# A change to a kernel

A Trainium2 kernel in raw Bass. Each change is traced through the code before it is run; then its result is given, and at the end why.

## The inputs

The reference program's inputs, by name, type and shape:

~~~text
x: float32 [2, 512, 512]
ctx_2048: float32 [2, 1024, 512]
mask_BxS2_bk0: bool [2, 1024]
mask_BxS2_ff1: float32 [2, 1024]
L0_attn_Wq: float32 [512, 512]
L0_attn_Wk: float32 [512, 512]
L0_attn_Wv: float32 [512, 512]
L0_attn_Wo: float32 [512, 512]
L0_ffn_gate_weight: float32 [16, 512]
L0_ffn_e_score_correction_bias: float32 [16]
L0_ffn_gate_proj: float32 [16, 352, 512]
L0_ffn_up_proj: float32 [16, 352, 512]
L0_ffn_down_proj: float32 [16, 512, 352]
L0_ffn_shared_gate_w: float32 [704, 512]
L0_ffn_shared_up_w: float32 [704, 512]
L0_ffn_shared_down_w: float32 [512, 704]
L1_attn_w_in: float32 [3072, 512]
L1_attn_w_out: float32 [512, 2048]
L1_attn_rms_w: float32 [512]
L1_xattn_Wq: float32 [512, 512]
L1_xattn_bq: float32 [512]
L1_xattn_Wk: float32 [512, 512]
L1_xattn_bk: float32 [512]
L1_xattn_Wv: float32 [512, 512]
L1_xattn_bv: float32 [512]
L1_xattn_Wqf: float32 [64, 32]
L1_xattn_Wkf: float32 [64, 32]
L1_xattn_Wo: float32 [512, 512]
L1_xattn_bo: float32 [512]
L1_ffn_w_shared1: float32 [512, 352]
L1_ffn_w_shared2: float32 [352, 512]
L1_ffn_w1: float32 [8, 512, 352]
L1_ffn_w2: float32 [8, 352, 512]
L1_ffn_w_router: float32 [512, 8]
~~~

## The kernel

This version passes the check below. Parts that the changes do not touch are left out, as marked.

~~~python
from contextlib import ExitStack
import concourse.bass as bass
from concourse import mybir
F32 = mybir.dt.float32
F32R = mybir.dt.float32r
BF16 = mybir.dt.bfloat16
I32 = mybir.dt.int32
U8 = mybir.dt.uint8
ALU = mybir.AluOpType
ACT = mybir.ActivationFunctionType
AX = mybir.AxisListType
P = 128
B, T, D = 2, 512, 512
NTOK = B * T
NT = NTOK // P
TT = T // P
KD = D // P
SC = 1024
CT = SC // P
# ... lines 20 to 25 left out
class Signal:
    def __init__(self, sem):
        self.sem, self.value, self.by, self.planned, self.raised = sem, {}, {}, 0, {}
    def plan(self, key, by=1):
        assert key not in self.value, key
        self.planned += by
        self.value[key], self.by[key] = self.planned, by
    def after(self, *key):
        return self.sem, self.value[key]
    def up(self, *key):
        step = 16 if self.by[key] >= 16 else 1
        self.raised[key] = self.raised.get(key, 0) + step
        assert self.raised[key] <= self.by[key], key
        return self.sem, step
class Chain:
    def __init__(self, sem):
        self.sem, self.n = sem, 0
    def up(self):
        self.n += 1
        return self.sem, 1
    def now(self):
        return self.sem, self.n
class Kernel:
    def __init__(self, nc, t, ctx):
        self.nc, self.t, self.ctx = nc, t, ctx
        self.pe, self.act, self.dve, self.pool, self.sp = nc.tensor, nc.scalar, nc.vector, nc.gpsimd, nc.sync
        self.signals = {}
        self.d = Chain(ctx.enter_context(nc.semaphore("dve_chain")))
        self.g = Chain(ctx.enter_context(nc.semaphore("pool_chain")))
        self.bank = [ctx.enter_context(nc.psum_tensor(f"bank{i}", [P, 512], F32)) for i in range(8)]
    def event(self, name, stage=""):
# ... lines 57 to 62 left out
        self.ones, self.earlier = self.sb("ones", [P], BF16), self.sb("earlier", [P], BF16)
        self.upto, self.full, self.number = self.sb("upto", [16, 16]), self.sb("full", [7]), self.sb("number", [64])
# ... lines 65 to 102 left out
    def sb(self, name, shape, dt=F32, scope=None):
        return (scope or self.ctx).enter_context(self.nc.sbuf_tensor(name, [P] + list(shape), dt))
# ... lines 105 to 111 left out
def low_part(dve, lo, src, hi, scale=None, bias=None):
    hi = hi.bitcast(F32)
    if bias is not None:
        return dve.scalar_tensor_tensor(out=lo, in0=src, scalar=bias, in1=hi, op0=ALU.add, op1=ALU.subtract)
    if scale is not None:
        return dve.scalar_tensor_tensor(out=lo, in0=src, scalar=scale, in1=hi, op0=ALU.mult, op1=ALU.subtract)
    return dve.tensor_tensor(lo, src, hi, ALU.subtract)
class Norm:
    def __init__(self, k, name, sb, y=None, rms=None, banks=None):
        self.k, self.name, self.rms, self.banks = k, name, rms, banks or [i % 4 for i in range(NT)]
        n, self.roots = NT, 1 if rms is None else 2
        self.stats, self.moments, self.var = k.stats, sb("moments", [n]), sb("var", [self.roots * n])
        self.inverse, self.u = sb("inv", [self.roots * n]), sb("u", [self.roots * n])
        self.inv = self.inverse[:, (self.roots - 1) * n:]
        self.y = [sb(f"y{i}", [D])[:, :] for i in range(4)] if y is None else y
        self.slots = min(n, len(self.y))
        self.s_y, self.s_t, self.s_hi, self.s_lo = (k.event(f"n_{x}") for x in ("y", "t", "hi", "lo"))
        self.s_shift, self.s_x, self.s_w = k.event("shift", "n"), k.event("moved", "n"), k.event("rms", "n")
        for i in range(n):
            for s in (self.s_y, self.s_t, self.s_hi, self.s_lo):
                s.plan((name, i))
        if rms is not None:
            self.w, self.ln, self.shift = sb("w", [KD]), sb("ln", [n]), sb("shift", [n])
            self.s_shift.plan((name,))
            self.s_x.plan((name,))
            self.s_w.plan((name,), 16)
# ... lines 138 to 155 left out
    def centre(self, i):
        e, X = self.k.dve, self.k.X
# ... lines 158 to 245 left out
    def act(self, meanwhile=lambda: None, then=lambda i: None):
        meanwhile()
        for i in range(NT):
            self.act_tile(i)
            then(i)
# ... lines 251 to 259 left out
    def pe(self, then=None):
# ... lines 261 to 277 left out
    def pool_tile(self, i):
        e, X = self.k.pool, self.k.X
# ... lines 280 to 285 left out
class Attention:
# ... lines 287 to 293 left out
    def __init__(self, k, name, w_qkv, w_out, heads, qtiles, hd, rotary=None, rms=None):
# ... lines 295 to 298 left out
        sb = lambda nm, shape, dt=F32: k.sb(f"{name}_{nm}", shape, dt, s)
        self.kt, self.vt, self.wt = qtiles, qtiles + 1, qtiles + 2
        self.WH, self.WL = sb("WH", [2 * qtiles + 2, KD, P], F32R), sb("WL", [2 * qtiles + 2, KD, P], F32R)
        self.raw = sb("raw", [2, KD, P])
# ... lines 303 to 311 left out
        self.PH, self.PL = [PHL[:, i, :] for i in range(2)], [PHL[:, 2 + i, :] for i in range(2)]
        self.top, self.total, self.inv = (sb(x, [self.SLOTS, 4]) for x in ("top", "total", "inv"))
# ... lines 314 to 317 left out
        self.norm = Norm(k, name, lambda nm, shape: sb(f"n_{nm}", shape),
                         [self.E[i][:, a * D:(a + 1) * D] for i in range(self.SLOTS) for a in range(2)], rms)
        self.head_rows = [(h, slice(h * hd, h * hd + hd)) for h in range(heads)]
        self.queries = [qtiles - 1] + list(range(qtiles - 1))
# ... lines 322 to 370 left out
    def plan(self):
        k, N = self.k, self.name
        sig = lambda x: k.event(x, "a")
# ... lines 374 to 377 left out
        self.s_proj, self.s_vt, self.s_s, self.s_tp, self.s_av, self.s_out = map(sig, (
            "proj", "vt", "s", "tp", "av", "out"))
        self.s_whi, self.s_hi, self.s_vev, self.s_vhi, self.s_ex, self.s_phi, self.s_ohi, self.s_rhi = map(
            sig, ("whi", "hi", "vev", "vhi", "ex", "phi", "ohi", "rhi"))
# ... lines 382 to 401 left out
        freed, ring, self.staged = [[], []], 0, {}
# ... lines 403 to 462 left out
        up, dn = slice(0, hd), slice(hd, P)
# ... lines 464 to 471 left out
        e, N = self.k.sp, self.name
# ... lines 473 to 517 left out
    def pool(self, entry):
        e, N = self.k.pool, self.name
# ... lines 520 to 528 left out
        last = self.causal[:, T - P:T]
# ... lines 530 to 557 left out
        e, N = self.k.pool, self.name
# ... lines 559 to 562 left out
        e, N = self.k.act, self.name
# ... lines 564 to 603 left out
        e, N = self.k.act, self.name
# ... lines 605 to 613 left out
        e, N = self.k.act, self.name
# ... lines 615 to 620 left out
        e, N = self.k.act, self.name
# ... lines 622 to 648 left out
    def dve(self, entry, loaded=None):
        e, N, X = self.k.dve, self.name, self.k.X
# ... lines 651 to 701 left out
        e, N, s = self.k.dve, self.name, self.slot[x]
# ... lines 703 to 708 left out
    def _dve_fill(self, m):
        e, N, X = self.k.dve, self.name, self.k.X
# ... lines 711 to 739 left out
        e, N = self.k.pe, self.name
        if entry is not None:
            e.wait_ge(*entry)
        emptied = {}
# ... lines 744 to 759 left out
        e, N, Q = self.k.pe, self.name, self.qtiles
# ... lines 761 to 798 left out
    def _pe_scores(self, m, emptied):
        e, N = self.k.pe, self.name
# ... lines 801 to 806 left out
        for ci, chunk in enumerate(self.CHUNKS):
# ... lines 808 to 811 left out
            for i, off in chunk:
                w = P * (i + 1)
                qs, ks = slice(b * T + i * P, b * T + i * P + P), slice(b * T, b * T + w)
# ... lines 815 to 823 left out
        e, N, sl = self.k.pe, self.name, m % self.SLOTS
# ... lines 825 to 839 left out
        e, N = self.k.pe, self.name
# ... lines 841 to 861 left out
class Memory:
    HALF = CT // 2
    def __init__(self, k, ctxT, ctx_rows, mask):
        self.k, self.ctxT, self.rows, self.mask = k, ctxT, ctx_rows, mask
        self.scale = float(D) ** -0.5
        self.scope = s = ExitStack()
        sb = lambda nm, shape, dt=F32: k.sb(f"m_{nm}", shape, dt, s)
# ... lines 869 to 872 left out
        self.mb, self.valid, self.ones = sb("mb", [B, SC], BF16), sb("valid", [B]), sb("ones", [P], BF16)
        self.E = [sb(f"E{i}", [SC]) for i in range(2)]
        self.PH, self.PL = [sb(f"PH{i}", [SC], F32R) for i in range(2)], [sb(f"PL{i}", [SC], F32R) for i in range(2)]
        self.top, self.total = sb("top", [NT, 2]), sb("total", [NT, 2])
        self.nb, self.inv = sb("nb", [NT]), sb("inv", [NT])
        self.norm = Norm(k, "m", lambda nm, shape: sb(f"n_{nm}", shape), banks=list(range(NT)))
        sig = lambda x: k.event(x, "m")
        self.s_mask, self.s_c0, self.s_c1, self.s_r = map(sig, ("mask", "c0", "c1", "r"))
        self.s_ones, self.s_mf, self.s_mb, self.s_clo_pool, self.s_rlo_pool = map(
            sig, ("ones", "mf", "mb", "clo_pool", "rlo_pool"))
        self.s_valid, self.s_clo_dve, self.s_rlo_dve = map(sig, ("valid", "clo_dve", "rlo"))
        self.s_chi, self.s_rhi, self.s_phi, self.s_ex = map(sig, ("chi", "rhi", "phi", "ex"))
        self.s_s, self.s_tp, self.s_out = map(sig, ("s", "tp", "out"))
# ... lines 886 to 948 left out
        for kk in which:
# ... lines 950 to 955 left out
    def act(self, entry):
        e = self.k.act
        e.wait_ge(*entry)
        self._context_high(0)
        for i in range(TT):
            self.norm.act_tile(i)
        self._rows_high(0)
        for i in range(TT, NT):
            self.norm.act_tile(i)
        for n in range(NT + 2):
            if n == TT:
                self._context_high(1)
            if 1 <= n <= NT:
                i = n - 1
                for h in range(2):
                    e.wait_ge(*self.s_tp.after(i, h))
                    if i >= 2:
                        e.wait_ge(*self.s_out.after(i - 2))
                    e.activation(self.PH[i % 2][:, h * 512:h * 512 + 512], self.k.bank[4 + h][:, :], ACT.Copy).then_inc(
                        *self.s_phi.up(i, h))
            if n == TT + 1:
                self._rows_high(1)
            if n < NT:
                e.wait_ge(*self.s_nb.after(n))
                if n >= 2:
                    e.wait_ge(*self.s_tp.after(n - 2, 1))
                for h in range(2):
                    e.activation(self.E[n % 2][:, h * 512:h * 512 + 512], self.k.bank[(2 * n + h) % 4][:, :], ACT.Exp,
                                 bias=self.nb[:, n:n + 1], scale=self.scale,
                                 accum_out=self.total[:, n, h:h + 1]).then_inc(*self.s_ex.up(n, h))
# ... lines 986 to 989 left out
        for kk in range(KD):
# ... lines 991 to 1055 left out
    def _dve_add(self, i):
        e, X = self.k.dve, self.k.X
# ... lines 1058 to 1073 left out
        emptied = {}
# ... lines 1075 to 1088 left out
    def _pe_out(self, i, emptied):
        e, b, bk = self.k.pe, i // TT, 6 + i % 2
        if i % TT == 0:
            e.wait_ge(*self.s_rlo_pool.after(b, CT - 2))
            e.wait_ge(*self.s_rlo_dve.after(b, CT - 1))
# ... lines 1094 to 1096 left out
        product(e, self.k.bank[bk][:, :], [(self.PH[i % 2][:, c * P:(c + 1) * P], self.PL[i % 2][:, c * P:(c + 1) * P])
                                           for c in range(CT)],
                [(self.RH[:, c, :], self.RL[:, c, :]) for c in range(CT)]).then_inc(*self.s_out.up(i))
        emptied[bk] = self.s_x.after(i)
# ... lines 1101 to 1111 left out
    def _pe_scores(self, i, emptied):
        e, b, ts = self.k.pe, i // TT, slice(i * P, i * P + P)
        if i % TT == 0:
            e.wait_ge(*self.s_clo_pool.after(b, KD - 1))
            if b == 1:
                e.wait_ge(*self.s_clo_dve.after(b, 2))
        for h in range(2):
# ... lines 1119 to 1121 left out
            product(e, self.k.bank[bk][:, :], [(self.k.YH[:, kk, ts], self.k.YL[:, kk, ts]) for kk in range(KD)],
                    [(self.CH[:, kk, a], self.CL[:, kk, a]) for kk in range(KD)], last=False)
            if i % TT == 0 and h == 0:
                e.wait_ge(*self.s_mb.after(b))
# ... lines 1126 to 1138 stand in the diff
        sb = lambda nm, shape, dt=F32: k.sb(f"{name}_{nm}", shape, dt, s)
        self.sb = sb
# ... lines 1141 to 1147 stand in the diff
        spare = [raw[:, a:a + D] for a in range(0, KD * cols - D + 1, D)] + [self.draw[:, c, :] for c in range(3)]
        self.back = [self.rows, spare + [sb(f"back{i}", [D])[:, :] for i in range(len(spare), NT)]]
        xb, ob = sb("xb", [self.XB * D]), sb("ob", [self.OB * D])
        self.xb, self.ob = ([x[:, i * D:(i + 1) * D] for i in range(n)] for x, n in ((xb, self.XB), (ob, self.OB)))
        self.scratch, self.taken = {"early": xb, "late": ob}, {"early": 0, "late": 0}
        self.XH, self.XL = sb("XH", [KD, P], F32R), sb("XL", [KD, P], F32R)
        self.gate = sb("gate", [INNER])
        self.HH, self.HL = sb("HH", [3, P], F32R), sb("HL", [3, P], F32R)
        self.rw, self.RH, self.RL = sb("rw", [KD, R]), sb("rh", [KD, R], F32R), sb("rl", [KD, R], F32R)
        self.bs, self.sc, self.den = sb("bs", [R]), sb("sc", [NT, R]), sb("den", [NT])
        self.chosen = sb("chosen", [NT + 1, R], BF16)
        self.idx = sb("idx", [top, NT], mybir.dt.uint32)
        self.wj = sb("wj", [top, NT])
        self.owner, self.ends = sb("owner", [64], mybir.dt.int32), sb("ends", [R + top], mybir.dt.int32)
        self.norm = Norm(k, name, lambda nm, shape: sb(f"n_{nm}", shape), self.rows)
        self.steps = [("shared", 0, i) for i in range(NT)] + [("routed", None, i) for i in range(self.NR)] + [
            ("shared", x, i) for x in range(1, shared) for i in range(NT)]
        self.first, self.last = NT, NT + self.NR - 1
        self.groups = 4 if bias is not None else 1
        self.experts = [0] + [shared + g * (R // self.groups) + x for x in range(R // self.groups)
                              for g in range(self.groups)] + list(range(1, shared))
        self.plan()
# ... lines 1170 to 1173 left out
        at = self.taken[where]
# ... lines 1175 to 1180 left out
    def banked(self, bank, at, shape):
        n = 1
        for x in shape:
            n *= x
        a = self.k.bank[bank][:, at:at + n]
        return a if len(shape) == 1 else a.rearrange("p (a b) -> p a b", b=shape[1])
    def out_bank(self, n):
        return 6 if n < self.first else 6 + n % 2
    def in_turn(self, a):
        return a.rearrange("p t (g s) -> p t s g", g=self.groups)
    def turns(self, a):
        return a.rearrange("p t (s g) -> p t s g", g=self.groups)
    def plan(self):
        k, N = self.k, self.name
        sig = lambda x: k.event(x, "f")
        self.s_router, self.s_bias = sig("router"), sig("bias")
# ... lines 1197 to 1208 stand in the diff
        self.s_across, self.s_turned = sig("across"), sig("turned")
        self.s_logits, self.s_pos, self.s_xt, self.s_g, self.s_u, self.s_ht, self.s_out = map(
            sig, ("logits", "pos", "xt", "g", "u", "ht", "out"))
# ... lines 1212 to 1216 left out
        for s_ in (self.s_rhi, self.s_rlo, self.s_logits, self.s_prob, self.s_chosen, self.s_pos, self.s_place,
                   self.s_owner, self.s_ends):
            s_.plan((N,))
# ... lines 1220 to 1232 stand in the diff
        for w in range(self.UB + 1, W + 1):
            self.s_passed.plan((N, w))
        for j in range(self.top):
            self.s_passed.plan((N, "choice", j))
# ... lines 1237 to 1256 left out
        self.adds = [(j, i) for j, b in ([(2, 0), (3, 0), (2, 1), (4, 0), (3, 1), (5, 0), (4, 1), (5, 1)] if self.ahead
                                         else [(j, b) for j in range(self.top) for b in range(B)])
                     for i in range(b * TT, b * TT + TT)]
        for j, i in self.adds:
# ... lines 1261 to 1269 stand in the diff
        e.dma_start(self.rw[:, :, :], self.router.rearrange("(k p) n -> p k n", p=P)).then_inc(*self.s_router.up(N))
        if self.bias is not None:
            e.dma_start(self.bs[:, :], self.bias.rearrange("(a n) -> a n", a=1).broadcast_to([P, self.R])).then_inc(
# ... lines 1273 to 1290 left out
    def _stored(self, i):
        e, N = self.k.sp, self.name
        e.wait_ge(*self.s_kept[i % self.OB].after(N, i))
# ... lines 1294 to 1308 stand in the diff
        m.then_inc(*self.s_dlo.up(N, 0))
        self._load_down(1)
        for w in (1, 2):
            self._up(w)
            self._down(w)
        for j in range(self.top):
            e.wait_ge(*self.s_idx.after(N, j))
            if j == 0:
                e.wait_ge(*self.k.s_cleared.after())
            for i in range(NT):
                e.indirect_dma_start(out=self.k.table[0:self.NR * P, :],
                                     out_offset=bass.IndirectOffsetOnAxis(ap=self.idx[:, j, i:i + 1], axis=0),
                                     in_=self.rows[i], in_offset=None).then_inc(*self.s_sent[j].up(N))
# ... lines 1322 to 1325 left out
        for w in range(4, W + 1):
# ... lines 1327 to 1331 left out
            e.sem_inc(*self.s_passed.up(N, w))
# ... lines 1333 to 1337 left out
        for j in range(2):
            self._choice_stored(j)
            if j:
                e.wait_ge(*self.s_ulo.after(N, W - 1))
# ... lines 1342 to 1358 left out
    def _choice_stored(self, j):
        e, reg = self.k.pool, self.k.pool_registers[4]
# ... lines 1361 to 1365 left out
        for reg, x in zip(to, loaded):
            e.reg_alu(reg, x, 1, ALU.max)
    def _pool_add(self, j, i):
        e, X, row, g = self.k.pool, self.k.X, self.back[j % 2][i], self.k.g
# ... lines 1370 to 1381 left out
    def halves(self):
        return (slice(0, P), slice(0, 2)), (slice(0, 96), slice(2, 3))
    def _load_up(self, w):
        e, N = self.k.pool, self.name
        if w:
            e.wait_ge(*self.s_ulo.after(N, w - 1))
        e.dma_start(self.uraw[:, :, :], self.w_up[self.experts[w]]).then_inc(*self.s_up.up(N, w))
    def _down_low(self, w, half):
        (ps, ks), b = half, self.down_buffer(w)
        return low_part(self.k.pool, self.DL[ps, b, ks, :], self.draw[ps, ks, :], self.DH[ps, b, ks, :])
    def _load_down(self, w):
        e, N, x = self.k.pool, self.name, self.experts[w]
        if w:
            e.wait_ge(*self.s_dlo.after(N, w - 1))
        e.dma_start(self.draw[:, 0:2, :], self.w_down[x, 0:256, :].rearrange("(k p) n -> p k n", p=P)).then_inc(
            *self.s_down.up(N, w))
        e.dma_start(self.draw[0:96, 2, :], self.w_down[x, 256:INNER, :]).then_inc(*self.s_down.up(N, w))
    def _up(self, w):
        e, N, b = self.k.pool, self.name, self.buffer(w)
        e.wait_ge(*self.s_up.after(N, w))
        e.tensor_copy(self.UH[:, b, :, :], self.uraw[:, :, :]).then_inc(*self.s_uhi.up(N, w))
        e.wait_ge(*self.s_uhi.after(N, w))
        low_part(e, self.UL[:, b, :, :], self.uraw[:, :, :], self.UH[:, b, :, :]).then_inc(*self.s_ulo.up(N, w))
        if w + 1 < len(self.experts):
            self._load_up(w + 1)
    def _down(self, w):
        e, N, b = self.k.pool, self.name, self.down_buffer(w)
        e.wait_ge(*self.s_down.after(N, w))
        for ps, ks in self.halves():
            m = e.tensor_copy(self.DH[ps, b, ks, :], self.draw[ps, ks, :])
        m.then_inc(*self.s_dhi.up(N, w))
        e.wait_ge(*self.s_dhi.after(N, w))
        for half in self.halves():
            m = self._down_low(w, half)
        m.then_inc(*self.s_dlo.up(N, w))
        if w + 1 < len(self.experts):
            self._load_down(w + 1)
    def act(self, entry):
        e, N, bank = self.k.act, self.name, self.k.bank
# ... lines 1421 to 1427 stand in the diff
            e.activation(self.sc[:, :, :], self._logits(), ACT.Sigmoid).then_inc(*self.s_prob.up(N))
        else:
            e.wait_ge(*self.s_shifted.after(N))
            e.activation(self.sc[:, :, :], self.sc[:, :, :], ACT.Exp).then_inc(*self.s_prob.up(N))
        for n in range(len(self.steps)):
            if n == self.first:
                self._act_rows(0)
            e.wait_ge(*self.s_g.after(N, n))
            if n >= 1:
                e.wait_ge(*self.s_ht.after(N, n - 1))
            e.activation(self.gate[:, :], bank[2 + n % 2][:, 0:INNER], ACT.Silu).then_inc(*self.s_gate.up(N, n))
            if self.first <= n < self.last:
                self._act_rows(n + 1 - self.first)
            e.wait_ge(*self.s_ht.after(N, n))
            if n >= 1:
                e.wait_ge(*self.s_out.after(N, n - 1))
            for ps, cs, src in self._transposed():
                m = e.activation(self.HH[ps, cs, :], src, ACT.Copy)
            m.then_inc(*self.s_hthi.up(N, n))
    def _act_logits(self, b):
        e, N = self.k.act, self.name
        e.wait_ge(*self.s_across.after(N, b))
        e.activation(self.ob[b][0:self.R, :], self.k.bank[4 + b][0:self.R, :], ACT.Copy).then_inc(*self.s_turned.up(N, b))
    def _act_rows(self, i):
        e, N = self.k.act, self.name
        e.wait_ge(*self.s_xt.after(N, i))
        if i >= 1:
# ... lines 1455 to 1471 stand in the diff
    def _logits(self):
        return self.k.bank[7][:, 0:NT * self.R].rearrange("p (t r) -> p t r", r=self.R)
    def dve(self, entry):
        e, N, X, bank = self.k.dve, self.name, self.k.X, self.k.bank
        e.wait_ge(*entry)
        e.wait_ge(*self.s_rhi.after(N))
        low_part(e, self.RL[:, :, :], self.rw[:, :, :], self.RH[:, :, :]).then_inc(*self.s_rlo.up(N))
        e.memset(self.chosen[:, NT, :], 0.0).then_inc(*self.k.d.up())
        self.norm.dve()
# ... lines 1481 to 1488 stand in the diff
                self._dve_rows(0)
            if n < len(self.steps) and self.gated:
# ... lines 1491 to 1500 left out
            if n < len(self.steps):
                e.wait_ge(*self.s_hthi.after(N, n))
                for ps, cs, src in self._transposed():
                    m = low_part(e, self.HL[ps, cs, :], src, self.HH[ps, cs, :])
                m.then_inc(*self.s_htlo.up(N, n))
            if n < NT:
                self._some(routing, 200 if n == NT - 1 else 10 if self.gated else 7)
# ... lines 1508 to 1517 stand in the diff
        for _ in range(n):
            next(steps, None)
    def _dve_rows(self, i):
        e, N = self.k.dve, self.name
# ... lines 1522 to 1524 left out
    def _evict(self, n):
        e, N, X = self.k.dve, self.name, self.k.X
        kind, x, i = self.steps[n]
        e.wait_ge(*self.s_out.after(N, n))
        if kind == "shared":
            if i in self.x_last:
                e.wait_ge(*self.x_last[i])
            e.tensor_tensor(X[:, i, :], self.k.bank[self.out_bank(n)][:, :], X[:, i, :], ALU.add).then_inc(*self.s_ev.up(N, n))
# ... lines 1533 to 1537 left out
    def _add(self, j, i):
        e, N, X = self.k.dve, self.name, self.k.X
# ... lines 1540 to 1547 left out
    def _ranks(self, v, same, before, ge, top):
# ... lines 1549 to 1564 left out
        e.tensor_scalar(before, before, 0.5 - top, None, ALU.is_ge).then_inc(*d.up())
# ... lines 1566 to 1571 left out
    def _largest(self, v, above):
        e, d, R, top = self.k.dve, self.k.d, self.R, self.top
        best, nth, both = self.banked(0, 384, [NT, 8]), self.banked(7, 256, [NT, R]), self.banked(7, 384, [NT, R])
        of, equal = self.scratched("of", "early", [NT]), self.scratched("equal", "early", [NT, R])
        each = lambda a: a.rearrange("p (t a) -> p t a", a=1).broadcast_to([P, NT, R])
        e.wait_ge(*d.now())
        for i in range(NT):
            e.max(out=best[:, i, :], in_=v[:, i, :]).then_inc(*d.up())
            yield
        least = best[:, :, top - 1:top].broadcast_to([P, NT, R])
        e.wait_ge(*d.now())
        e.tensor_tensor(above, v, least, ALU.is_gt).then_inc(*d.up())
        yield
        e.tensor_tensor(equal, v, least, ALU.is_equal).then_inc(*d.up())
        yield
        e.wait_ge(*d.now())
        e.tensor_reduce(of, above, AX.X, ALU.add).then_inc(*d.up())
        yield
        self._sums(nth, equal)
        yield
        e.wait_ge(*d.now())
        e.tensor_tensor(nth, nth, each(of), ALU.add).then_inc(*d.up())
        yield
        e.wait_ge(*d.now())
# ... lines 1596 to 1604 stand in the diff
        late = lambda name, shape: self.scratched(name, "late", shape)
# ... lines 1606 to 1612 stand in the diff
        e.memset(self.go[:, :, 0:1], 0.0).then_inc(*d.up())
        yield
        kept = self.taken["early"]
        if self.bias is not None:
            G, TOPG, factor = self.groups, 2, 2.5
            S_ = R // G
            bs, cb, gb = self.banked(0, 144, [R]), self.banked(0, 160, [NT, R]), self.banked(0, 288, [NT, G])
            ch, pair, gs = early("ch", [NT, R]), early("pair", [NT * G, 6]), early("gs", [NT, G])
            gt, before = early("gt", [NT * G, S_]), self.banked(0, 320, [NT, G])
            ge = [early(f"ge{i}", [NT, G]) for i in range(2)]
# ... lines 1623 to 1629 stand in the diff
                                ALU.add).then_inc(*d.up())
                yield
            flat = lambda a: a.rearrange("p t (g s) -> p (t g) s", g=G)
# ... lines 1633 to 1639 left out
            for to in (gs, gb):
                e.tensor_reduce(to.rearrange("p t g -> p (t g)"), pair, AX.X, ALU.max).then_inc(*d.up())
                yield
            group = yield from self._ranks(gs, gb, before, ge, TOPG)
            gf = group.rearrange("p t g -> p (t g)")
            e.wait_ge(*d.now())
# ... lines 1646 to 1652 stand in the diff
            e.wait_ge(*self.s_logits.after(N))
            e.tensor_reduce(mx, lg, AX.X, ALU.max).then_inc(*d.up())
            yield
            e.wait_ge(*d.now())
            e.tensor_tensor(sc, lg, each(mx), ALU.subtract).then_inc(*self.s_shifted.up(N))
            yield
            e.wait_ge(*self.s_prob.after(N))
            rest = self.banked(0, 144, [NT])
            e.tensor_reduce(rest, sc, AX.X, ALU.add).then_inc(*d.up())
            yield
            e.wait_ge(*d.now())
            e.reciprocal(rest, rest).then_inc(*d.up())
            yield
# ... lines 1666 to 1684 stand in the diff
        more, tiles, below = early("more", [R, 7]), self.banked(0, 480, [R]), early("below", [R, R])
        end, before, place = late("end", [R]), early("before", [R]), late("place", [NT, R])
# ... lines 1687 to 1694 left out
        e.tensor_reduce(tiles, more, AX.X, ALU.add).then_inc(*d.up())
        yield
        e.wait_ge(*d.now())
        e.scalar_tensor_tensor(out=below, in0=tiles.rearrange("p (a r) -> p a r", a=1).broadcast_to([P, R, R]),
                               scalar=1.0, in1=self.k.upto[:, 0:R, 0:R], op0=ALU.add, op1=ALU.mult).then_inc(*d.up())
        yield
        e.wait_ge(*d.now())
        e.tensor_reduce(end, below, AX.X, ALU.add).then_inc(*d.up())
# ... lines 1703 to 1708 left out
        e.scalar_tensor_tensor(out=place, in0=before.rearrange("p (a r) -> p a r", a=1).broadcast_to([P, NT, R]),
                               scalar=float(P), in1=self.k.bank[0][:, 0:NT * R].rearrange("p (t r) -> p t r", r=R),
# ... lines 1711 to 1717 stand in the diff
                e.wait_ge(*self.s_idx.after(N, j - 2))
            e.scalar_tensor_tensor(out=one[j % 2], in0=order, scalar=float(j + 1), in1=place,
                                   op0=ALU.is_equal, op1=ALU.mult).then_inc(*d.up())
            yield
            e.wait_ge(*d.now())
# ... lines 1723 to 1729 stand in the diff
        yield
        e.wait_ge(*d.now())
        e.tensor_reduce(den, share, AX.X, ALU.add).then_inc(*d.up())
# ... lines 1733 to 1747 left out
        for j in range(self.top):
            e.wait_ge(*d.now())
            e.scalar_tensor_tensor(out=one[j % 2], in0=order, scalar=float(j + 1), in1=share,
# ... lines 1751 to 1759 stand in the diff
        e.tensor_scalar(self.ends[0:1, 0:R], end[0:1, :], float(self.s_out.value[N, NT - 1]), None, ALU.add).then_inc(
            *d.up())
        yield
        x = R - self.top
        e.tensor_scalar(self.ends[0:1, R:], end[0:1, x:], float(self.s_stored.value[N, 0] - 1), None, ALU.add).then_inc(
            *self.s_ends.up(N))
        yield
        for a in range(0, NR, 4 * NT):
# ... lines 1768 to 1774 left out
            e.tensor_reduce(count[0:1, a:a + n], past[0:1, 0:n, :], AX.X, ALU.add).then_inc(*d.up())
# ... lines 1776 to 1780 left out
    def pe(self, entry):
        e, N, bank = self.k.pe, self.name, self.k.bank
        e.wait_ge(*entry)
        self.norm.pe(self._pe_logits)
        for b in range(B):
# ... lines 1786 to 1792 stand in the diff
                self._pe_down(n - 1, at, emptied)
# ... lines 1794 to 1800 stand in the diff
            if n >= 1 and n != self.first:
                self._pe_down(n - 1, at, emptied)
            if n < len(self.steps):
                e.wait_ge(*(self.s_hid if self.gated else self.s_gate).after(N, n))
# ... lines 1805 to 1810 left out
        e, N = self.k.pe, self.name
# ... lines 1812 to 1817 left out
        emptied[0] = self.s_xlo.after(N, i)
    def _pe_logits(self, i):
        e, N, R = self.k.pe, self.name, self.R
# ... lines 1821 to 1828 left out
    def _pe_turn_logits(self, b):
        e, N, R = self.k.pe, self.name, self.R
# ... lines 1831 to 1834 left out
        if b == B - 1:
            m.then_inc(*self.s_logits.up(N))
    def _pe_places(self, emptied):
        e, N, R = self.k.pe, self.name, self.R
# ... lines 1839 to 1841 left out
        e.wait_ge(*self.s_chosen.after(N))
# ... lines 1843 to 1846 left out
        e.matmul(out, self.k.ones[:, :], self.chosen[:, NT:, :].broadcast_to([P, NT + 1, R]), start=False, stop=True).then_inc(*self.s_pos.up(N))
        emptied[0] = self.s_place.after(N)
    def _weights_at(self, n, at):
        e, N = self.k.pe, self.name
        kind, x, i = self.steps[n]
        if kind == "shared":
            w = 0 if x == 0 else len(self.experts) - 1
            if i == 0:
                e.wait_ge(*self.s_ulo.after(N, w))
# ... lines 1856 to 1861 left out
            m = min(8, self.NR - i)
            self._load_bounded(e, self.k.pe_loaded[0:m], self.k.pe_registers[i // 8 % 2][0:m], self.owner[0:1, i:i + m])
# ... lines 1864 to 1870 stand in the diff
        self._weights_at(n, at)
        buf = at[n][1]
        if kind == "shared":
# ... lines 1874 to 1879 left out
        for x, done in ((0, self.s_g), (1, self.s_u)) if self.gated else ((0, self.s_g),):
# ... lines 1881 to 1883 left out
            product(e, bank[bk][:, 0:INNER], lhs, [(flat(self.UH[:, buf, kk, a]), flat(self.UL[:, buf, kk, a]))
                                                   for kk in range(KD)]).then_inc(*done.up(N, n))
            emptied[bk] = (self.s_hid if x else self.s_gate).after(N, n)
    def _pe_down(self, n, at, emptied):
        e, N, bk = self.k.pe, self.name, self.out_bank(n)
        kind, x, i = self.steps[n]
        reg, _, buf = at[n]
        if reg is None:
            if i == 0:
                e.wait_ge(*self.s_dlo.after(N, 0 if x == 0 else len(self.experts) - 1))
        else:
            e.wait_ge(self.s_dlo.sem, reg)
# ... lines 1896 to 1899 left out
        product(e, self.k.bank[bk][:, :], [(self.HH[0:rows, c, :], self.HL[0:rows, c, :])
                                           for c, (_, rows) in enumerate(ITILES)],
                [(flat(self.DH[0:rows, buf, c, :]), flat(self.DL[0:rows, buf, c, :]))
                 for c, (_, rows) in enumerate(ITILES)]).then_inc(*self.s_out.up(N, n))
        emptied[bk] = self.s_ev.after(N, n)
    def done(self, i):
# ... lines 1906 to 1909 left out
class Linear:
    HN, HD, FD = 16, 32, 64
    G, VA, NP = P // 32, 33, 8
    PAIRS = {5: (0, 1, 2), 6: (3, 4, 5), 7: (6, 7)}
    def __init__(self, k, t, free):
        self.k, self.t, self.free = k, t, free
        HN, HD, FD, VA, NP = self.HN, self.HD, self.FD, self.VA, self.NP
        self.scope = s = ExitStack()
        sb = lambda nm, shape, dt=F32: k.sb(f"lin_{nm}", shape, dt, s)
# ... lines 1919 to 1925 left out
        self.raw = sb("raw", [KD, D])
# ... lines 1927 to 1944 left out
        self.norm = Norm(k, "lin", lambda nm, shape: sb(f"n_{nm}", shape),
                         [self.bo[:, :]] + [self.acc[:, :, :].rearrange("p a e -> p (a e)")[:, i * D:(i + 1) * D]
                                            for i in range(2)], banks=[(2 * i + 3) % 4 for i in range(NT)])
        sig = lambda x: k.event(x, "l")
        self.s_w, self.s_small, self.s_fr, self.s_ctx, self.s_am, self.s_bo = map(
            sig, ("w", "small", "fr", "ctx", "am", "bo"))
        self.s_frz, self.s_zero, self.s_flo, self.s_wlo_pool, self.s_clo_pool = map(
            sig, ("frz", "zero", "flo", "wlo", "clo_pool"))
# ... lines 1953 to 1955 left out
        self.s_wlo_dve, self.s_clo_dve, self.s_klo, self.s_v, self.s_kf, self.s_vlo, self.s_kflo = map(
            sig, ("wlo_dve", "clo_dve", "lo", "v", "kf", "vlo", "kflo"))
# ... lines 1958 to 2012 left out
    def weights(self, x, kk, a):
# ... lines 2014 to 2156 left out
    def _sums_high(self):
        e = self.k.act
        e.wait_ge(*self.s_acc.after(B - 1, 7))
        for h in range(2):
            ps, es = slice(h * self.FD, (h + 1) * self.FD), slice(h * self.VA, (h + 1) * self.VA)
# ... lines 2162 to 2180 left out
    def dve(self, entry):
        e, d, bank, X = self.k.dve, self.k.d, self.k.bank, self.k.X
        HD, VA = self.HD, self.VA
# ... lines 2184 to 2248 left out
    def _sums_low(self):
        e, FD, VA = self.k.dve, self.FD, self.VA
        for h in range(2):
            ps, es = slice(h * FD, (h + 1) * FD), slice(h * VA, (h + 1) * VA)
# ... lines 2253 to 2363 left out
    def _pe_contract(self, b, i, emptied):
# ... lines 2365 to 2367 left out
        for r, ps in self.PAIRS.items():
# ... lines 2369 to 2373 left out
            for d, p in enumerate(ps):
                fs, at = slice(p * P, p * P + P), d * 4 * VA
                both = self.vHL[i % 2][:, :, 2 * p:2 * p + 2, :].rearrange("p x h e -> p x (h e)")
# ... lines 2377 to 2425 left out
    def _pe_project(self, b, i, emptied):
# ... lines 2427 to 2430 left out
        e.wait_ge(*self.s_olo.after(b, i))
        e.wait_ge(*emptied[r])
# ... lines 2433 to 2438 stand in the diff
def program(nc, t):
    with ExitStack() as ctx:
# ... lines 2441 to 2452 left out
        rows = lambda x: x.rearrange("b (t p) d -> p (b t) d", p=P)
        for i, s in enumerate(s_in):
            k.sp.dma_start(k.X[:, 2 * i:2 * i + 2, :], rows(t["x"])[:, 2 * i:2 * i + 2, :]).then_inc(*s.up())
# ... lines 2456 to 2466 left out
        entry = None
        stages = (
# ... lines 2469 to 2480 stand in the diff
            stage.pool(entry)
            stage.act(entry)
# ... lines 2483 to 2490 left out
        for i in range(NT):
            k.sp.wait_ge(*stage.done(i))
            k.sp.dma_start(rows(t["out"])[:, i:i + 1, :], k.X[:, i:i + 1, :]).then_inc(*s_end.up())
        k.sp.wait_ge(*s_end.after())
_OUT = [((B, T, D), "float32")]
def _laid_out(i):
# ... lines 2497 to 2500 left out
    def qkv(wq, wk, wv):
        steps = np.stack([np.concatenate([by_rows(x) for x in parts], axis=2) for parts in zip(wq, wk, wv)])
# ... lines 2503 to 2558 left out
~~~

## The check

Each version is built for the chip and then run in the instruction-level simulator with its race detector on. The run must end, and the outputs must be finite and agree with the reference within bounds. A version can fail by a data race, a semaphore race, a deadlock, NaN or inf, wrong values, a read of memory that it has not written, or a refusal by the build. The simulator fills memory that was never written with NaN and refuses most reads of bytes that still belong to an earlier tile.

## Change 1, to the kernel above

~~~diff
--- before.py
+++ after.py
@@ -1126,13 +1126,17 @@
             e.matmul(self.k.bank[bk][:, :], self.ones[:, :], self.mb[:, b, a], start=False, stop=True).then_inc(
                 *self.s_s.up(i, h))
             emptied[bk] = self.s_ex.after(i, h)
+    def freed(self):
+        raw = [self.s_clo_pool.after(B - 1, KD - 1), self.s_clo_dve.after(B - 1, KD - 2)]
+        rows = [self.s_rlo_pool.after(B - 1, CT - 2), self.s_rlo_dve.after(B - 1, CT - 1)]
+        return {"raw": raw, "draw": rows, "weights": [self.s_s.after(NT - 1, 1)]}
     def end(self):
         self.scope.close()
         return self.s_x.after(NT - 1)
 class Mixture:
     XB, OB, UB, DB = 3, 2, 3, 3
-    def __init__(self, k, name, w_up, w_down, routed, shared, gated, router, bias, top):
-        self.k, self.name, self.w_up, self.w_down = k, name, w_up, w_down
+    def __init__(self, k, name, w_up, w_down, routed, shared, gated, router, bias, top, freed, turn, apart=0):
+        self.k, self.name, self.w_up, self.w_down, self.freed, self.turn = k, name, w_up, w_down, freed, turn
         self.R, self.shared, self.gated, self.router, self.bias, self.top = routed, shared, gated, router, bias, top
         self.NR = (top * NTOK + routed * (P - 1)) // P
         self.scope = s = ExitStack()
@@ -1141,7 +1145,10 @@
         R, cols = routed, INNER * (2 if gated else 1)
         self.cols = cols
         self.uraw, self.draw = sb("uraw", [KD, cols]), sb("draw", [3, D])
-        self.UH, self.UL = sb("UH", [self.UB, KD, cols], F32R), sb("UL", [self.UB, KD, cols], F32R)
+        self.UH = sb("UH", [self.UB, KD, cols], F32R)
+        if apart:
+            sb("apart", [apart])
+        self.UL = sb("UL", [self.UB, KD, cols], F32R)
         self.DH, self.DL = sb("DH", [self.DB, 3, D], F32R), sb("DL", [self.DB, 3, D], F32R)
         self.rows = [sb(f"row{i}", [D])[:, :] for i in range(NT)]
         raw = self.uraw[:, :, :].rearrange("p k n -> p (k n)")
@@ -1197,12 +1204,13 @@
         self.s_up, self.s_down = sig("up"), sig("down")
         self.s_xin = [sig(f"x_in{i}") for i in range(self.XB)]
         self.s_kept = [sig(f"kept{i}") for i in range(self.OB)]
-        self.s_uhi_act, self.s_dhi_act, self.s_rhi, self.s_prob = map(sig, ("uhi_act", "dhi_act", "rhi", "prob"))
+        self.s_dhi_act, self.s_rhi, self.s_prob = map(sig, ("dhi_act", "rhi", "prob"))
         self.s_xhi, self.s_gate, self.s_hthi = map(sig, ("xhi", "gate", "hthi"))
         self.s_uhi, self.s_ulo, self.s_dhi, self.s_dlo = map(sig, ("uhi", "ulo", "dhi", "dlo"))
         self.s_sent = [sig(f"sent{j}") for j in range(6)]
         self.s_got = [[sig(f"got{x}_{i}") for i in range(NT)] for x in range(2)]
-        self.s_passed, self.s_stored = sig("passed"), sig("stored")
+        self.s_passed, self.s_stored, self.s_routed = sig("passed"), sig("stored"), sig("routed")
+        self.s_routed.plan((N,))
         self.s_rlo, self.s_shifted, self.s_chosen, self.s_place, self.s_idx, self.s_owner, self.s_ends = map(
             sig, ("rlo", "shifted", "chosen", "place", "idx", "owner", "ends"))
         self.s_xlo, self.s_hid, self.s_htlo, self.s_ev, self.s_x = map(sig, ("xlo", "hid", "htlo", "ev", "x"))
@@ -1220,13 +1228,11 @@
         for b in range(B):
             self.s_across.plan((N, b))
             self.s_turned.plan((N, b))
-        for kk in range(KD):
-            self.s_uhi_act.plan((N, kk))
         for i in range(2):
             self.s_dhi_act.plan((N, i))
         for w in range(len(self.experts)):
             self.s_up.plan((N, w), 16)
-            for s_ in (self.s_ulo, self.s_dlo) + ((self.s_uhi, self.s_dhi) if w else ()):
+            for s_ in (self.s_ulo, self.s_dlo, self.s_uhi) + ((self.s_dhi,) if w else ()):
                 s_.plan((N, w))
             self.s_down.plan((N, w), 32)
         W = len(self.experts)
@@ -1261,9 +1267,9 @@
             self.s_x.plan((N, j, i))
         self.added = {}
     def buffer(self, w):
-        return (self.s_ulo.value[self.name, w]) % self.UB
+        return (self.s_ulo.value[self.name, w] + self.turn) % self.UB
     def down_buffer(self, w):
-        return (self.s_dlo.value[self.name, w]) % self.DB
+        return (self.s_dlo.value[self.name, w] + self.turn) % self.DB
     def sp(self, entry):
         e, N = self.k.sp, self.name
         e.wait_ge(*entry)
@@ -1294,15 +1300,17 @@
         e.sem_inc(*self.s_stored.up(N, i))
     def pool(self, entry):
         e, N, W = self.k.pool, self.name, len(self.experts)
+        for x in self.freed["raw"]:
+            e.wait_ge(*x)
+        self._load_up(0)
+        for x in self.freed["draw"]:
+            e.wait_ge(*x)
+        self._load_down(0)
+        for x in self.freed["weights"]:
+            e.wait_ge(*x)
+        self._up(0)
         e.wait_ge(*entry)
-        self._load_up(0)
-        self._load_down(0)
         e.wait_ge(*self.norm.s_y.after(N, NT - 1))
-        for kk in range(KD):
-            e.wait_ge(*self.s_uhi_act.after(N, kk))
-            m = low_part(e, self.UL[:, self.buffer(0), kk, :], self.uraw[:, kk, :], self.UH[:, self.buffer(0), kk, :])
-        m.then_inc(*self.s_ulo.up(N, 0))
-        self._load_up(1)
         for i, half in enumerate(self.halves()):
             e.wait_ge(*self.s_dhi_act.after(N, i))
             m = self._down_low(0, half)
@@ -1421,7 +1429,7 @@
         e.wait_ge(*entry)
         e.wait_ge(*self.s_router.after(N))
         e.activation(self.RH[:, :, :], self.rw[:, :, :], ACT.Copy).then_inc(*self.s_rhi.up(N))
-        self.norm.act(then=self._act_first)
+        self.norm.act(meanwhile=self._act_first, then=lambda i: self._act_logits(0) if i == TT else None)
         self._act_logits(1)
         if self.bias is not None:
             e.wait_ge(*self.s_logits.after(N))
@@ -1455,17 +1463,11 @@
             e.wait_ge(*(self.s_u if self.gated else self.s_g).after(N, self.first + i - 1))
         e.activation(self.XH[:, :, :], self.k.bank[0][:, :].rearrange("p (c t) -> p c t", c=KD), ACT.Copy).then_inc(
             *self.s_xhi.up(N, i))
-    def _act_first(self, i):
-        e, N, b, db = self.k.act, self.name, self.buffer(0), self.down_buffer(0)
-        if i < KD:
-            e.wait_ge(*self.s_up.after(N, 0))
-            e.activation(self.UH[:, b, i, :], self.uraw[:, i, :], ACT.Copy).then_inc(*self.s_uhi_act.up(N, i))
-        if i == TT:
-            self._act_logits(0)
-        if KD <= i < KD + 2:
-            e.wait_ge(*self.s_down.after(N, 0))
-            ps, ks = self.halves()[i - KD]
-            e.activation(self.DH[ps, db, ks, :], self.draw[ps, ks, :], ACT.Copy).then_inc(*self.s_dhi_act.up(N, i - KD))
+    def _act_first(self):
+        e, N, db = self.k.act, self.name, self.down_buffer(0)
+        e.wait_ge(*self.s_down.after(N, 0))
+        for i, (ps, ks) in enumerate(self.halves()):
+            e.activation(self.DH[ps, db, ks, :], self.draw[ps, ks, :], ACT.Copy).then_inc(*self.s_dhi_act.up(N, i))
     def _transposed(self):
         src = self.k.bank[1][:, 0:3 * P].rearrange("p (c t) -> p c t", c=3)
         return (slice(0, P), slice(0, 2), src[:, 0:2, :]), (slice(0, 96), slice(2, 3), src[0:96, 2:3, :])
@@ -1481,8 +1483,7 @@
         routing = self._route()
         adds, done = self.adds, 0
         self.x_last = {}
-        if self.bias is None:
-            self._some(routing, 4)
+        self._some(routing, 4 if self.bias is None else 10)
         for n in range(len(self.steps) + 1):
             if n == self.first:
                 self._evict(n - 1)
@@ -1508,10 +1509,9 @@
             if n == self.last and self.ahead:
                 self.x_last.update({i: self.added[self.ahead - 1, i] for i in range(NT)})
             if n > self.last + 1:
-                upto = min(5 * (n - self.last - 1), len(adds) - (len(self.steps) - n))
-                for j, i in adds[done:upto]:
+                for j, i in adds[done:done + 5]:
                     self._add(j, i)
-                done = upto
+                done = min(done + 5, len(adds))
         for j, i in adds[done:]:
             self._add(j, i)
     def _some(self, steps, n):
@@ -1596,9 +1596,7 @@
         e.scalar_tensor_tensor(out=both, in0=nth, scalar=float(top), in1=equal, op0=ALU.is_le,
                                op1=ALU.mult).then_inc(*d.up())
         yield
-        e.wait_ge(*d.now())
-        e.tensor_tensor(above, above, both, ALU.add).then_inc(*d.up())
-        yield
+        return both
     def _route(self):
         e, d, N, R = self.k.dve, self.k.d, self.name, self.R
         early = lambda name, shape: self.scratched(name, "early", shape)
@@ -1606,7 +1604,7 @@
         den, sc, lg = self.den[:, :], self.sc[:, :, :], self._logits()
         each = lambda a: a.rearrange("p (t a) -> p t a", a=1).broadcast_to([P, NT, R])
         self.go, chosen = self.banked(7, P, [NT, R]), early("chosen", [NT, R])
-        e.wait_ge(*self.s_logits.after(N))
+        e.wait_ge(*(self.s_logits if self.bias is None else self.s_prob).after(N))
         e.memset(self.go, 1.0).then_inc(*d.up())
         yield
         e.wait_ge(*d.now())
@@ -1623,7 +1621,6 @@
             e.wait_ge(*self.s_bias.after(N))
             e.tensor_copy(bs, self.bs[:, :]).then_inc(*d.up())
             yield
-            e.wait_ge(*self.s_prob.after(N))
             e.wait_ge(*d.now())
             for to in (cb, ch):
                 e.tensor_tensor(to, sc, bs.rearrange("p (a r) -> p a r", a=1).broadcast_to([P, NT, R]),
@@ -1646,7 +1643,7 @@
             e.tensor_tensor(gt, c4, gf.rearrange("p (n a) -> p n a", a=1).broadcast_to([P, NT * G, S_]),
                             ALU.mult).then_inc(*d.up())
             yield
-            yield from self._largest(gt.rearrange("p (t g) s -> p t (g s)", g=G), chosen)
+            level = yield from self._largest(gt.rearrange("p (t g) s -> p t (g s)", g=G), chosen)
         else:
             factor = 1.0
             mx = early("mx", [NT])
@@ -1666,19 +1663,20 @@
             e.wait_ge(*d.now())
             e.tensor_tensor(sc, sc, each(rest), ALU.mult).then_inc(*d.up())
             yield
-            yield from self._largest(sc, chosen)
-        C, self.taken["early"] = chosen, kept
+            level = yield from self._largest(sc, chosen)
+        self.taken["early"] = kept
         mine, share = late("mine", [NT, R]), late("share", [NT, R])
         e.wait_ge(*d.now())
-        e.tensor_copy(self.turns(self.chosen[:, 0:NT, :]), self.in_turn(C)).then_inc(*self.s_chosen.up(N))
-        yield
-        e.tensor_copy(self.turns(mine), self.in_turn(C)).then_inc(*d.up())
+        e.tensor_tensor(self.turns(self.chosen[:, 0:NT, :]), self.in_turn(chosen), self.in_turn(level),
+                        ALU.add).then_inc(*self.s_chosen.up(N))
+        yield
+        e.tensor_tensor(self.turns(mine), self.in_turn(chosen), self.in_turn(level), ALU.add).then_inc(*d.up())
         yield
         e.wait_ge(*d.now())
         nth = self.banked(7, 256, [NT, R])
         self._sums(nth, mine)
         yield
-        order = late("order", [NT, R])
+        order = self.banked(7, 384, [NT, R])
         e.wait_ge(*d.now())
         e.tensor_tensor(order, nth, mine, ALU.mult).then_inc(*d.up())
         yield
@@ -1711,7 +1709,7 @@
                                op0=ALU.mult, op1=ALU.add).then_inc(*self.s_place.up(N))
         yield
         ones = late("one", [2 * NT, R])
-        one, spot = [ones[:, 0:NT, :], ones[:, NT:, :]], late("spot", [self.top, NT])
+        one, spot = [ones[:, 0:NT, :], ones[:, NT:, :]], self.banked(7, 128, [self.top, NT])
         e.wait_ge(*self.s_place.after(N))
         for j in range(self.top):
             if j >= 2:
@@ -1723,7 +1721,7 @@
             e.tensor_reduce(spot[:, j, :], one[j % 2], AX.X, ALU.add).then_inc(*d.up())
             yield
             e.wait_ge(*d.now())
-            e.tensor_copy(self.idx[:, j, :], spot[:, j, :]).then_inc(*self.s_idx.up(N, j))
+            e.tensor_scalar(self.idx[:, j, :], spot[:, j, :], 1.0, None, ALU.mult).then_inc(*self.s_idx.up(N, j))
             yield
         yield from self._tables(end, ones, late("count", [self.NR]))
         e.tensor_tensor(self.turns(share), self.in_turn(sc), self.turns(mine), ALU.mult).then_inc(*d.up())
@@ -1751,9 +1749,10 @@
                                    op0=ALU.is_equal, op1=ALU.mult).then_inc(*d.up())
             yield
             e.wait_ge(*d.now())
-            e.tensor_reduce(self.wj[:, j, :], one[j % 2], AX.X, ALU.add).then_inc(*d.up())
+            e.tensor_reduce(self.wj[:, j, :], one[j % 2], AX.X, ALU.add).then_inc(
+                *(self.s_routed.up(N) if j == self.top - 1 else d.up()))
             yield
-        e.wait_ge(*d.now())
+        e.wait_ge(*self.s_routed.after(N))
     def _tables(self, end, ones, count):
         e, d, N, R, NR = self.k.dve, self.k.d, self.name, self.R, self.NR
         past = ones[:, :, :].rearrange("p n r -> p (n r)").bitcast(BF16).rearrange("p (n r) -> p n r", r=R)
@@ -1786,7 +1785,7 @@
             self._pe_turn_logits(b)
         emptied = {i: self.norm.s_lo.after(N, NT - 4 + i) for i in range(4)}
         emptied.update({4 + b: self.s_turned.after(N, b) for b in range(B)})
-        emptied[7] = self.s_place.after(N)
+        emptied[7] = self.s_routed.after(N)
         at = {}
         for n in range(len(self.steps) + 1):
             if n == self.first:
@@ -1794,7 +1793,7 @@
                 self._pe_rows(0, emptied)
             if n < len(self.steps):
                 self._pe_up(n, at, emptied)
-            if n == 3:
+            if n == 2:
                 self._pe_places(emptied)
             if self.first <= n < self.last:
                 self._pe_rows(n + 1 - self.first, emptied)
@@ -1864,7 +1863,7 @@
         reg = self.k.pe_registers[i // 8 % 2][i % 8]
         v = e.snap(reg, min_val=1, max_val=64)
         e.wait_ge(self.s_ulo.sem, reg)
-        at[n] = (reg, bass.ds(v % self.UB, 1), bass.ds(v % self.DB, 1))
+        at[n] = (reg, bass.ds((v + self.turn) % self.UB, 1), bass.ds((v + self.turn) % self.DB, 1))
     def _pe_up(self, n, at, emptied):
         e, N, bank = self.k.pe, self.name, self.k.bank
         kind, x, i = self.steps[n]
@@ -2433,6 +2432,9 @@
         product(e, self.k.bank[r][:, :], [(self.oH[i % 2][:, c, :], self.oL[i % 2][:, c, :]) for c in range(KD)],
                 [self.weights("o", c, slice(0, D)) for c in range(KD)]).then_inc(*self.s_out.up(b, i))
         emptied[r] = self.s_x.after(b, i)
+    def freed(self):
+        queries = [self.s_q.after(B - 1, KD - 1)]
+        return {"raw": queries, "draw": [], "weights": []}
     def end(self):
         self.scope.close()
         return self.s_x.after(B - 1, TT - 1)
@@ -2469,12 +2471,12 @@
                 lambda: Attention(k, "a0", t["a0_qkv"], t["a0_wo"], heads=4, qtiles=1, hd=32),
                 lambda: Memory(k, t["ctxT"], t["ctx"], t["mem_mask"]),
                 lambda: Mixture(k, "f0", t["f0_up"], t["f0_down"], routed=16, shared=2, gated=True,
-                                router=t["f0_router"], bias=t["f0_bias"], top=6),
+                                router=t["f0_router"], bias=t["f0_bias"], top=6, freed=stage.freed(), turn=2),
                 lambda: Attention(k, "a1", t["a1_qkv"], t["a1_wo"], heads=2, qtiles=4, hd=64, rotary=t["rotary"],
                                   rms=t["rms_w"]),
                 lambda: Linear(k, t, stage.projections_done()),
                 lambda: Mixture(k, "f1", t["f1_up"], t["f1_down"], routed=8, shared=1, gated=False,
-                                router=t["f1_router"], bias=None, top=2))
+                                router=t["f1_router"], bias=None, top=2, freed=stage.freed(), turn=1, apart=256))
         for make in stages:
             stage = make()
             stage.sp(entry)
~~~

### Trace

1. The hunks in order.
- `Memory.freed` is new: it names last values of s_clo_pool, s_clo_dve, s_rlo_pool, s_rlo_dve and s_s.
- `Mixture.__init__` takes freed, turn and apart. An optional `apart` tensor sits between UH and UL.
- `s_uhi_act` is dropped, `s_uhi` is planned for w = 0, and `s_routed` is new.
- `buffer` and `down_buffer` add `self.turn`; UB = DB = 3.
- `pool` loads weights 0 before `entry` and calls `_up(0)`.
- `act` runs `_act_first` as `meanwhile`; `_act_first` now only makes DH.
- `dve` steps routing 10 times when bias exists, and the adds cadence changes.
- `_largest` returns `both`; the sum moves into the two consumers.
- `_route` waits s_prob at its start; `order` moves to bank 7 at 384 and `spot` to bank 7 at 128; idx is made by `tensor_scalar`.
- The last wj reduce raises s_routed. `emptied[7]` becomes s_routed, and places are issued at n == 2.
- `at[n]` uses `(v + turn) % UB`.
- `Linear.freed` is new, and the stage list passes `freed=stage.freed()`.

2. Buffer numbers. ulo values for stage f0 begin at 1 (w = 0), since `plan` adds one per expert. If f0 has 16 + 2 = 18 experts, its values are 1..18; f1 with 8 + 1 = 9 experts has 19..27. For f0 w = 0: (1+2)%3 = 0; w = 1 gives 1; w = 17 gives (18+2)%3 = 2. For f1 w = 0: (19+1)%3 = 2. The PE index `(v + self.turn) % self.UB` uses the same v as the semaphore value, so static and dynamic indices agree. `snap` has max_val 64, and 27 fits.

3. Pool order for w = 0. `_load_up(0)` has `if w:` false, so it has no wait of its own; the order comes from `freed["raw"]`. `_up(0)` waits s_up 0, copies to UH, waits s_uhi 0 (now planned), subtracts, raises s_ulo 0, and calls `_load_up(1)`, which waits s_ulo 0. The removed explicit `_load_up(1)` is thus replaced and not doubled. Next the down low part waits `s_dhi_act` 0 and 1, then `_load_down(1)`, then `for w in (1, 2)`. s_ulo stays raised by Pool alone in sequence. Is s_uhi's count still consistent? Its plan covers every w and `_up` raises every w: 18 of 18.

4. Early loading: which bytes do uraw, draw, UH and UL take while Memory still runs? `stage.freed()` is called in the lambda while `stage` is the previous stage. In the loop `stage = make()`, the argument is evaluated before rebinding, so it is Memory for f0 and Linear for f1. `end()` closes the previous scope, so addresses overlap Memory's. The first SBUF tensors of Memory (lines 869 to 872) are left out; among them are by name the raw rows, CH/CL and RH/RL.

5. f0 sizes: uraw KD·cols with cols = 2·INNER. `halves` puts 96 rows in the third tile, so INNER = 352 and cols = 704. uraw is 4·704·4 = 11264 B, draw 6144 B, UH 3·11264 = 33792 B, UL the same. UH's slot 0 covers 17408 to 28672, and UL's slot 0 covers 51200 to 62464, relative to the scope start. Memory's context is KD·SC fp32 = 16384 B, and CH and CL are 16384 B each. If the order were raw context (16384), raw rows (16384), CH and CL, then uraw sits in the context and draw at 11264 to 17408 spans context and rows, which matches `"raw"` and `"draw"`. UH slot 0 at 17408 to 28672 would lie in the rows raw (16384 to 32768), whose last reads rows waits cover. UL slot 0 at 51200 to 62464 would lie in CL (49152 to 65536), last read by scores `s_s(NT-1, 1)`. The deliberate turn = 2 fits this layout exactly, though the declaring lines are left out.

6. Completeness of the waits in `Memory.freed`. raw waits s_clo_pool (1, 3) and s_clo_dve (1, 2). `_pe_scores` waits exactly the same pair for b = 1, so those are the low-part readers of the raw context. ACT's `_context_high` reads precede them, since the low part needs the high part of each kk. rows waits match the pair in `_pe_out`. s_s (7, 1) follows the last product over CH/CL. The ones/mb matmul raises it, and the Trainium skill's tensor engine page says matmuls complete in program order, so one increment on the last is enough.

7. f1 after Linear. `freed` gives only s_q (1, 3). cols = 352: uraw 5632 B, draw 6144 B, UH 3·5632 = 16896 B, apart 1024 B, UL 16896 B. uraw is 0 to 5632, draw to 11776, UH to 28672, UL from 29696. Slot 2 of UH is 23040 to 28672, and slot 2 of UL is 29696 + 11264 = 40960 to 46592. Linear's layout (lines 1919 to 1944) is left out, and only its `raw` of KD·D = 8192 B is printed. The offset 40960 is five times 8192, so `apart` places UL slot 2 on a tensor boundary deliberately. Whether the 23040 to 28672 and 40960 to 46592 ranges are query weights or inputs dead after s_q cannot be read. `"draw": []` needs 5632 to 11776 to be dead by s_q as well. No printed line contradicts it.

8. Cycles across stages. Pool of f0 waits on Memory's s_s, raised by PE in Memory, whose emission precedes. Memory's Pool work ends before this program point. Does PE in Memory need Pool of f0? No. ACT in f0: `_act_first` waits s_down 0, loaded by Pool before it reaches `entry`; the norm follows. Pool then waits s_y NT-1 and the two s_dhi_act. No loop appears.

9. ACT writes DH slot: `_act_first` runs after `e.wait_ge(*entry)`, which is Memory's s_x last, so DH bytes are free. Is `draw` low part ordered? It waits s_dhi_act. `norm.act(meanwhile=..., then=...)` matches its signature; `_act_logits(0)` is called after tile 4. `meanwhile` for ACT delays tiles, no more.

10. Router start. `_act_logits(1)` after the norm; with bias, ACT waits s_logits then writes sc and raises s_prob. `_route` first waits s_prob for bias. The memset of `self.go` in bank 7 at 128 is then ordered after ACT's sigmoid read of bank 7, a PSUM bank collision otherwise. For bias None, s_logits is enough: ACT does not read bank 7 there. The first 10 steps come before the n loop; which step needs PE? s_chosen feeds PE and s_place, much later than 10. The 10 steps need s_prob and s_bias. ACT's sigmoid precedes its gate loop, so no cycle.

11. Steps before places: `_pe_places` moves from n = 3 to n = 2. PE at n = 2 waits s_chosen. DVE must reach s_chosen without needing PE past that wait. PE at n = 2 has issued up(0..2) and down(0), down(1) only after `n >= 1` in the same trip, after places. DVE loop trip n contains the hid, htlo and `_some(routing, 10)`. DVE before `_some(routing, 10)` in trip 2 needs s_hthi 2, which needs ACT to wait s_out 1, and s_ht 2. PE issues down(1) after places in trip 2, and transposes 2 later.
By the printed `_some` calls alone, s_chosen must be raised within the pre-loop 10 plus trips 0 and 1: 10 + 20 = 30 yields for f0.

12. Count f0 yields up to s_chosen. memset 1, memset 2 (go): 2. bs copy: 3. cb, ch: 5. Then lines 1633 to 1639 hold the pair adds; pair has 6 columns from 4 members, so perhaps up to 6 steps: 11. Two max reduces: 13. `_ranks` on [NT,4]: about 8 steps, 21. Mask gt: 22 or 23. `_largest`: 8 max yields, 31, then is_gt, is_equal, reduce, sums, add, both: 37. The s_chosen op is the 38th resume. The partly unseen counts are at least: 5 + 0 + 2 + 1 (ranks) + 1 + 14 = 23, so the printed part alone is under 30.

13. Is 38 past what is available? Old: pre-loop 0, places at n = 3 allows trips 0, 1, 2, 30 slices by the printed calls; the old path had 1 more (wait-add in `_largest`), giving 39 by the same estimate, over 30. The old code passes, so either the estimate or the placement is off. The difference needs a direct comparison. The same removed `yield` shortens both branches by one, and in the printed calls 0 + 3·10 became 10 + 2·10, so f0's printed allowance is unchanged while its need falls by one. By the printed calls, step 12's guess at `_ranks` therefore decides nothing: f0 is no worse than the passing code.

14. f1 has no left-out steps in its branch, so it can be counted exactly. Two go memsets: 2. `mx`, subtract, `rest`, reciprocal, multiply: 7. `_largest`: eight `e.max` give 15; is_gt 16, is_equal 17, `of` 18, `_sums` 19, add 20, `both` 21. `_sums` is a plain call. The `s_chosen` instruction is issued by the 22nd `next`. Printed supply before DVE's wait on `s_hthi` 2: 4 + 7 + 7 = 18. Before the change it was 4 + 21 = 25 against 23.

15. Following it: PE trip 2 issues `_pe_up(2)`, then `_pe_places` with `e.wait_ge(*self.s_chosen.after(N))`. The transposes of step 2 come after it. ACT's `s_hthi` 2 needs `s_ht` 2. DVE trip 2 waits `s_hthi` 2 before `_some`, with 18 of 22 routing steps issued. PE waits DVE, DVE waits ACT, ACT waits PE. Only an extra `_some` in lines 1491 to 1500 would break this; none is printed.

16. PSUM moves. `order` over `both` (bank 7, 384): `both` is last read by the two adds; `d.now()` waits on the second, and the first is earlier on DVE. `spot` over `go` at 128: at most 48 columns for f0, after the sums. `emptied[7]` now waits s_routed, covering these uses. PE reaches bank 7 at the first odd routed step, after the 200-slice drain, so no loop arises there. The adds cadence only alters DVE order; adds wait on their gathers.

17. Weighing: the riskiest accesses, early loads into old stages, fit the printed sizes. The f1 routing shortfall of 22 against 18 is a closed wait cycle on every schedule, and is the forecast: a deadlock in f1, subject to the left-out ten lines of the DVE loop.

Verdict before the run: it deadlocks (chance of passing: 35 in 100).

### Result

The version failed with a data race.

~~~text
RaceCondition: Single-core race (core 0)
WRITE(a1_VH) without proper synchronization with prior op READ(f0_DH) which is PE instruction #5005, but this WRITE is only synchronized with PE instructions through #4996.
Prior Instruction I-17927 :  PE Matmult out=[dt.float32@bank6_set:[[512, 128], [1, 512]]] in=[dt.float32r@f0_DH_set+4096:[[4608, 96], [1, 512]], dt.float32r@f0_HL_set+256:[[384, 96], [1, 128]]] start_tensor_calc=False stop_tensor_calc=True tile_size=(128, 128) tile_position=(0, 0)  update:S[out]++1
Current Instruction I-18429 :  PL Memset out=[dt.float32@a1_VH_set:[[2048, 128], [1, 2048]]] mode=Const constant=0 
~~~

## Trying a fix

Pool's memset of `a1_VH` overlaps PE read #5005 of `f0_DH`, and is ordered only behind #4996, nine instructions earlier, one `product` of three chunks. Bank 6, `out` and element offset 4096 (slot 2) fit f0's final down, step 78 of 0 to 78. With `ahead`, `adds` holds 8·4 = 32 entries. The change's `adds[done:done + 5]` starts at trip 72 and exhausts them in trip 78. `_evict(78)`, which waits for step 78's `s_out`, can come only in trip 79. The last `s_x`, likely a1's entry, therefore precedes that wait. A repair must keep one add per remaining trip; the old `upto` bound does. A second count is short too: f1 needs 22 routing steps before `s_chosen`, but 4 + 7 + 7 gives 18, likely a deadlock; an initial 8 supplies 22.

~~~diff
--- before.py
+++ after.py
@@ -1484,5 +1484,5 @@
         adds, done = self.adds, 0
         self.x_last = {}
-        self._some(routing, 4 if self.bias is None else 10)
+        self._some(routing, 8 if self.bias is None else 10)
         for n in range(len(self.steps) + 1):
             if n == self.first:
@@ -1510,7 +1510,8 @@
                 self.x_last.update({i: self.added[self.ahead - 1, i] for i in range(NT)})
             if n > self.last + 1:
-                for j, i in adds[done:done + 5]:
+                upto = min(5 * (n - self.last - 1), len(adds) - (len(self.steps) - n))
+                for j, i in adds[done:upto]:
                     self._add(j, i)
-                done = min(done + 5, len(adds))
+                done = upto
         for j, i in adds[done:]:
             self._add(j, i)
~~~

Trip 78 now stops at 31 adds and trip 79 issues the last after `_evict(78)`, so the last `s_x` follows step 78's product. The eight initial f1 steps pass `s_shifted` at the fourth and then wait for `s_prob`, which ACT raises before its gate loop, so no cycle opens. The main risk is a second fault behind the first: early loads over Linear's unseen layout, or f0's partly unseen routing count. Chance of passing: 77 in 100.

The patched version passed the check.

The pass confirms the restored `upto` bound, which cures the named race: the last add again follows the last eviction. It does not show that "likely a deadlock" was real. The 18 counts printed `_some` calls only, with lines 1491 to 1500 unread, so the move from 4 to 8 is a guess. The eviction's trip and three matmuls per chunk also rest on left-out lines, and so do f0's use of the `ahead` list and the last `s_x` as a1's entry. The race fits the 32-entry list: the other printed list has 48 entries for f0, which five per trip would not exhaust by trip 79. The try's "must keep one add per remaining trip" asks more than the named race needs: at five adds per trip, holding only the last add back until after `_evict(78)` would give the same order. The chip is untested.

## Why change 1 failed

A stage's last signal frees its memory only if it follows every engine's last use of that memory. Here PE's last read is covered by DVE's wait on `s_out` 78. Before the change, `len(adds) - (len(self.steps) - n)` allowed 31 adds in trip 78 and 32 in trip 79, which kept (5, 7) behind that wait.

The rule comes from the message. The Trainium skill's overview says the engines run in parallel and unsynced access to the same memory is a real hazard, so a chip could also read zeroed weights (not run).

The trace in hindsight. Step 16 closed the deciding hunk with "The adds cadence only alters DVE order; adds wait on their gathers". It assumed that the order of the final add against the last eviction carried nothing. Running `adds[done:done + 5]` over 32 adds and trips 72 to 79 would have shown 32 reached at 78. The removed term `len(adds) - (len(self.steps) - n)` visibly holds one add back per remaining trip.

Step 14's count of the printed calls holds as far as it goes, but steps 15 and 17 draw more from it than it gives. The 22 against 18 covered only printed `_some` calls, yet step 17 called the shortfall "a closed wait cycle on every schedule" while conceding unread loop lines. The first run stopped at a race, and the patched version also changed the initial count, so neither run shows such a cycle. Step 5's layout is inferred from sizes, not established; nothing in the results contradicts it.

To carry over. When a change repaces work whose last signal frees a stage's memory, run the new and old counters to the final trip and check that this signal still follows the last eviction and the last product.
